# A change to a kernel

A Trainium2 kernel in raw Bass. Each change is traced through the code before it is run; then its result is given, and at the end why.

## The inputs

From the reference program:

~~~python
kernel_name = 'mk_adj_resnorm_d2_adj_r2_2b12ed'
_drawn_inputs = setup_inputs
def setup_inputs(seed: int=0):
    np.random.seed(seed)
    _w = jnp.asarray
    def _rec_inputs():
        import jax
        import jax.numpy as jnp
        _gk = jax.random.key(seed)
        x = -0.000929 + 1 * jax.random.normal(jax.random.fold_in(_gk, 1), (2048, 128), jnp.float32)
        _w = (1.0 + jnp.arange(2048, dtype=jnp.float32)) ** (-0.5)
        _w = _w / _w.mean()
        _pij = jnp.clip(0.000976562 * _w[:, None] * _w[None, :], 0.0, 1.0)
        _a = jax.random.uniform(jax.random.fold_in(_gk, 2), (2048, 2048)) < _pij
        _a = jnp.logical_or(_a, jnp.eye(2048, dtype=bool))
        _af = _a.astype(jnp.float32)
        _af = _af * jax.random.uniform(jax.random.fold_in(_gk, 3), (2048, 2048), jnp.float32, 0.05, 1)
        adj = _af
        return (x, adj)
    x, adj = _rec_inputs()
    def _L0_gnn_setup():
        import jax, jax.numpy as jnp
        import numpy as np
        N = 4096
        D = 128
        key = jax.random.key(seed)
        kx, ka, kw1, kw2 = jax.random.split(key, 4)
        x = jax.random.normal(kx, (N, D), dtype=jnp.float32)
        A = jax.random.uniform(ka, (N, N), dtype=jnp.float32)
        s = 0.05
        W1 = jax.random.normal(kw1, (D, D), dtype=jnp.float32) * s
        b1 = jnp.zeros((D,), dtype=jnp.float32)
        W2 = jax.random.normal(kw2, (D, D), dtype=jnp.float32) * s
        b2 = jnp.zeros((D,), dtype=jnp.float32)
        return {'x': x, 'A': A, 'W1': W1, 'b1': b1, 'W2': W2, 'b2': b2}
    _L0_gnn_all = _L0_gnn_setup()
    _L0_gnn_in = {k: v for k, v in _L0_gnn_all.items() if k in ('W1', 'b1', 'W2', 'b2')}
    del _L0_gnn_all
    def _L1_gnn_setup():
        import jax, jax.numpy as jnp
        import numpy as np
        N = 4096
        F_IN = 128
        FILTERS = 128
        EDGE_PROB = 0.004
        key = jax.random.key(seed)
        k_x, k_a, k_w1, k_w2, k_w3 = jax.random.split(key, 5)
        x = jax.random.normal(k_x, (N, F_IN), dtype=jnp.float32)
        A = (jax.random.uniform(k_a, (N, N)) < EDGE_PROB).astype(jnp.float32)
        scale = 1.0 / np.sqrt(F_IN)
        W1 = jax.random.normal(k_w1, (F_IN, FILTERS), dtype=jnp.float32) * scale
        W2 = jax.random.normal(k_w2, (F_IN, FILTERS), dtype=jnp.float32) * scale
        W3 = jax.random.normal(k_w3, (F_IN, FILTERS), dtype=jnp.float32) * scale
        return {'x': x, 'A': A, 'W1': W1, 'W2': W2, 'W3': W3}
    _L1_gnn_all = _L1_gnn_setup()
    _L1_gnn_in = {k: v for k, v in _L1_gnn_all.items() if k in ('W1', 'W2', 'W3')}
    del _L1_gnn_all
    return {'x': x, 'adj': adj, 'L0_gnn_W1': _L0_gnn_in['W1'], 'L0_gnn_b1': _L0_gnn_in['b1'], 'L0_gnn_W2': _L0_gnn_in['W2'], 'L0_gnn_b2': _L0_gnn_in['b2'], 'L1_gnn_W1': _L1_gnn_in['W1'], 'L1_gnn_W2': _L1_gnn_in['W2'], 'L1_gnn_W3': _L1_gnn_in['W3']}
def setup_inputs(seed=0):
    import zlib
    import numpy as np
    out = dict(_drawn_inputs(seed))
    spreads = {'L0_gnn_b1': (0.0, 0.1), 'L0_gnn_b2': (0.0, 0.1)}
    factors = {}
    for name, (base, spread) in spreads.items():
        noise = np.random.default_rng([zlib.crc32(name.encode()), seed]).standard_normal(out[name].shape)
        drawn = base * np.exp(spread * noise) if base else spread * noise
        out[name] = jnp.asarray(drawn.astype(out[name].dtype))
    for name, factor in factors.items():
        out[name] = (out[name] * factor).astype(out[name].dtype)
    return out
~~~

## The kernel

This version passes the check below.

~~~python
from contextlib import ExitStack
import concourse.bass as bass
from concourse import mybir
P = 128
N = 2048
D = 128
TILES = N // P
CHUNK = 512
CHUNKS = N // CHUNK
TPC = CHUNK // P
GROUPS = 4
STREAMED = TILES // GROUPS - 1
BLOCKS = GROUPS * STREAMED
RING = 4
HOPS = 5
NORMED = (1, 4)
WEIGHTED = (0, 2, 3, 4)
TURNED = (1, 2, 3)
POST_AT = 2
ACT_STEPS = {
    0: {2: ["evacuate"], 6: ["operand"]},
    1: {4: ["evacuate"], 10: ["operand"]},
    2: {4: ["evacuate"], 6: ["operand"]},
    3: {4: ["evacuate"], 6: ["operand"]},
    4: {4: ["evacuate"]},
}
DVE_STEPS = {
    0: {6: ["operand"]},
    1: {6: ["residual", "stats", "moments"], 8: ["apply"], 10: ["operand"]},
    2: {6: ["operand"], 7: ["products"]},
    3: {6: ["operand"], 7: ["products"]},
    4: {6: ["products"], 7: ["stats"], 8: ["moments"], 9: ["apply"]},
}
NORM_STEPS = 4
EPS = 1e-5
assert BLOCKS % RING == 0 and TPC == GROUPS == CHUNKS
F32 = mybir.dt.float32
F32R = mybir.dt.float32r
ALU = mybir.AluOpType
ACT = mybir.ActivationFunctionType
W1, W2, V1, V2, V3, B1, B2 = 0, D, 2 * D, 3 * D, 4 * D, 5 * D, 5 * D + 1
PARAMS = 5 * D + 2
def graph_layers(nc: bass.Bass, a_t, x_t, x_rows, params, out_rows):
    with ExitStack() as ctx:
        def sb(name, shape, dt=F32):
            return ctx.enter_context(nc.sbuf_tensor(name, shape, dt))
        def psum(name, shape, dt=F32):
            return ctx.enter_context(nc.psum_tensor(name, shape, dt))
        def sem(name):
            return ctx.enter_context(nc.semaphore(name))
        adj = sb("adj", [P, CHUNKS, BLOCKS, CHUNK])
        resident_high = sb("resident_high", [P, CHUNKS, GROUPS, CHUNK], F32R)
        resident_low = sb("resident_low", [P, CHUNKS, GROUPS, CHUNK], F32R)
        ring_high = sb("ring_high", [P, RING, CHUNK], F32R)
        ring_low = sb("ring_low", [P, RING, CHUNK], F32R)
        operand_high = sb("operand_high", [P, 2, TILES, D], F32R)
        operand_low = sb("operand_low", [P, 2, TILES, D], F32R)
        nodes = sb("nodes", [P, TILES, D])
        par = sb("par", [P, PARAMS])
        ident = sb("ident", [P, P])
        chunk_t = sb("chunk_t", [P, CHUNK])
        stats = sb("stats", [P, TPC, 6])
        moments = sb("moments", [P, TPC, 2])
        variance = sb("variance", [P, TPC])
        exponent = sb("exponent", [P, TPC])
        rstd = sb("rstd", [P, TPC])
        xt = nodes[:].rearrange("p t d -> p (t d)")
        staged = nodes[:].rearrange("p (j t) d -> p j (t d)", j=GROUPS)
        sums = psum("sums", [P, CHUNKS, CHUNK])
        turned = psum("turned", [P, TPC, D])
        weighted = psum("weighted", [P, TPC, D])
        first_banks = [sums[:, 1, :], sums[:, 2, :], sums[:, 3, :], turned[:].rearrange("p t d -> p (t d)")]
        adj_in = [sem(f"adj_in{n}") for n in range(BLOCKS)]
        staged_in = [sem(f"staged_in{j}") for j in range(GROUPS)]
        x_t_in = [sem(f"x_t_in{g}") for g in range(CHUNKS)]
        weights_in = sem("weights_in")
        x_in = sem("x_in")
        params_in = sem("params_in")
        ident_zero = sem("ident_zero")
        ident_ready = sem("ident_ready")
        high_ready = sem("high_ready")
        low_ready = sem("low_ready")
        block_used = sem("block_used")
        resident_high_ready = sem("resident_high_ready")
        resident_low_ready = sem("resident_low_ready")
        first_multiplied = sem("first_multiplied")
        chunk_summed = sem("chunk_summed")
        chunk_evacuated = sem("chunk_evacuated")
        post_multiplied = sem("post_multiplied")
        operand_high_ready = sem("operand_high_ready")
        taken_over = sem("taken_over")
        residual_added = sem("residual_added")
        norm_step = sem("norm_step")
        exponent_ready = sem("exponent_ready")
        rstd_ready = sem("rstd_ready")
        out_stored = sem("out_stored")
        block = ctx.enter_context(nc.Block())
        @block.sync
        def _(sp):
            def load_streamed(c, n):
                k = n // STREAMED * (STREAMED + 1) + n % STREAMED
                sp.dma_start(adj[:, c, n, :], a_t[c, :, k, :]).then_inc(adj_in[n], 16)
            def load_staged(c, j):
                sp.dma_start(staged[:, j, :], a_t[c, :, j * (STREAMED + 1) + STREAMED, :]).then_inc(staged_in[j], 16)
            sp.dma_start(par[:, W1:W1 + D], params[:, W1:W1 + D]).then_inc(weights_in, 16)
            for g in range(CHUNKS):
                part = slice(g * CHUNK, (g + 1) * CHUNK)
                sp.dma_start(xt[:, part], x_t[:, part]).then_inc(x_t_in[g], 16)
            for n in range(BLOCKS):
                load_streamed(0, n)
                if n % STREAMED == STREAMED - 1:
                    sp.wait_ge(first_multiplied, n // STREAMED + 1)
                    load_staged(0, n // STREAMED)
            sp.dma_start(par[:, W2:], params[:, W2:]).then_inc(params_in, 16)
            for c in range(1, CHUNKS):
                for n in range(BLOCKS):
                    sp.wait_ge(adj_in[n], 16 * c)
                    load_streamed(c, n)
                    if n % STREAMED == STREAMED - 1:
                        sp.wait_ge(resident_low_ready, (c - 1) * GROUPS + n // STREAMED + 1)
                        load_staged(c, n // STREAMED)
            sp.wait_ge(resident_low_ready, CHUNKS * GROUPS)
            sp.dma_start(nodes[:], x_rows).then_inc(x_in, 16)
            for c in range(CHUNKS):
                sp.wait_ge(norm_step, (CHUNKS + c + 1) * NORM_STEPS)
                sp.dma_start(out_rows[:, c * TPC:(c + 1) * TPC, :],
                             nodes[:, c * TPC:(c + 1) * TPC, :]).then_inc(out_stored, 16)
            sp.wait_ge(out_stored, 16 * CHUNKS)
        @block.gpsimd
        def _(pool):
            nc.gpsimd.memset(ident[:], 0.0).then_inc(ident_zero, 1)
            pool.wait_ge(ident_zero, 1)
            nc.gpsimd.affine_select(out=ident[:], in_=ident[:], compare_op=ALU.not_equal, fill=1.0, base=0,
                                    pattern=[[-1, P]], channel_multiplier=1).then_inc(ident_ready, 1)
            nc.gpsimd.memset(exponent[:], -0.5).then_inc(exponent_ready, 1)
            pool.wait_ge(exponent_ready, 1)
            with pool.Fori(0, len(NORMED) * CHUNKS) as n:
                pool.wait_ge(norm_step, n * NORM_STEPS + 3)
                nc.gpsimd.tensor_tensor(rstd[:], variance[:], exponent[:], ALU.pow).then_inc(rstd_ready, 1)
        @block.tensor
        def _(pe):
            def post(hop, c):
                g = hop * CHUNKS + c
                pe.wait_ge(chunk_evacuated, g + 1)
                pe.wait_ge(taken_over, CHUNKS + g)
                for t in range(TPC):
                    tile = chunk_t[:, t * P:(t + 1) * P]
                    if hop in TURNED:
                        last = nc.tensor.transpose(turned[:, t, :], tile, ident[:])
                    if hop in WEIGHTED:
                        w = {0: W2, 2: V1, 3: V2, 4: V3}[hop]
                        last = nc.tensor.matmul(weighted[:, t, :], tile, par[:, w:w + D], start=True, stop=True)
                last.then_inc(post_multiplied, 1)
            def first_product(g):
                pe.wait_ge(x_t_in[g], 16)
                for t in range(TPC):
                    k = g * TPC + t
                    last = nc.tensor.matmul(first_banks[g][:, t * D:(t + 1) * D], xt[:, k * P:(k + 1) * P],
                                            par[:, W1:W1 + D], start=True, stop=True)
                last.then_inc(first_multiplied, 1)
            def chunk(hop, c, before):
                g = hop * CHUNKS + c
                for k in range(TILES):
                    j, i = k // (STREAMED + 1), k % (STREAMED + 1)
                    if isinstance(c, int) and i == 0:
                        pe.wait_ge(taken_over, hop * CHUNKS + j + 1)
                    if k == POST_AT and before:
                        post(*before)
                    y_high, y_low = operand_high[:, hop % 2, k, :], operand_low[:, hop % 2, k, :]
                    out = sums[:, c, :]
                    if i < STREAMED:
                        n = j * STREAMED + i
                        a_high, a_low = ring_high[:, n % RING, :], ring_low[:, n % RING, :]
                        pe.wait_ge(high_ready, g * BLOCKS + n + 1)
                    else:
                        a_high, a_low = resident_high[:, c, j, :], resident_low[:, c, j, :]
                        if hop == 0:
                            pe.wait_ge(resident_high_ready, c * GROUPS + j + 1)
                    nc.tensor.matmul(out, y_high, a_high, start=(k == 0), stop=False)
                    nc.tensor.matmul(out, y_low, a_high, start=False, stop=False)
                    if i < STREAMED:
                        pe.wait_ge(low_ready, g * BLOCKS + n + 1)
                    elif hop == 0:
                        pe.wait_ge(resident_low_ready, c * GROUPS + j + 1)
                    last = nc.tensor.matmul(out, y_high, a_low, start=False, stop=(k == TILES - 1))
                    if i < STREAMED:
                        last.then_inc(block_used, 1)
                last.then_inc(chunk_summed, 1)
            pe.wait_ge(weights_in, 16)
            for g in range(CHUNKS):
                first_product(g)
            pe.wait_ge(ident_ready, 1)
            for hop in range(HOPS):
                chunk(hop, 0, (hop - 1, CHUNKS - 1) if hop else None)
                with pe.Fori(1, CHUNKS) as c:
                    chunk(hop, c, (hop, c - 1))
            post(HOPS - 1, CHUNKS - 1)
        @block.scalar
        def _(act):
            def evacuate(hop, c):
                if hop == 0:
                    act.wait_ge(params_in, 16)
                act.wait_ge(chunk_summed, hop * CHUNKS + c + 1)
                if hop <= 1:
                    b = (B1, B2)[hop]
                    nc.scalar.activation(chunk_t[:], sums[:, c, :], ACT.Relu, bias=par[:, b:b + 1]
                                         ).then_inc(chunk_evacuated, 1)
                else:
                    nc.scalar.activation(chunk_t[:], sums[:, c, :], ACT.Copy).then_inc(chunk_evacuated, 1)
            def post_step(n, hop, c):
                for step in ACT_STEPS[hop].get(n, ()):
                    if step == "evacuate":
                        evacuate(hop, c)
                    else:
                        operand_tiles(hop, c)
            def operand_tiles(hop, c):
                if hop == 1:
                    act.wait_ge(norm_step, (c + 1) * NORM_STEPS)
                    source = nodes[:, bass.ts(c, TPC), :]
                else:
                    act.wait_ge(post_multiplied, hop * CHUNKS + c + 1)
                    source = weighted[:] if hop == 0 else turned[:]
                nc.scalar.activation(operand_high[:, (hop + 1) % 2, bass.ts(c, TPC), :], source, ACT.Copy
                                     ).then_inc(operand_high_ready, 1)
            def first_tiles(g):
                act.wait_ge(first_multiplied, g + 1)
                nc.scalar.activation(operand_high[:, 0, g * TPC:(g + 1) * TPC, :], first_banks[g], ACT.Copy
                                     ).then_inc(operand_high_ready, 1)
            def chunk(hop, c, before):
                g = hop * CHUNKS + c
                for n in range(BLOCKS):
                    if before:
                        post_step(n, *before)
                    j, i = n // STREAMED, n % STREAMED
                    if hop == 0:
                        if i == 0 and not before:
                            first_tiles(j)
                        act.wait_ge(adj_in[n], 16 * c + 16)
                    if before or n >= RING:
                        act.wait_ge(block_used, g * BLOCKS + n - RING + 1)
                    nc.scalar.activation(ring_high[:, n % RING, :], adj[:, c, n, :], ACT.Copy).then_inc(high_ready, 1)
                    if hop == 0 and i == STREAMED - 1:
                        act.wait_ge(staged_in[j], 16 * c + 16)
                        nc.scalar.activation(resident_high[:, c, j, :], staged[:, j, :], ACT.Copy
                                             ).then_inc(resident_high_ready, 1)
            for hop in range(HOPS):
                chunk(hop, 0, (hop - 1, CHUNKS - 1) if hop else None)
                with act.Fori(1, CHUNKS) as c:
                    chunk(hop, c, (hop, c - 1))
            evacuate(HOPS - 1, CHUNKS - 1)
        @block.vector
        def _(dve):
            def residual(c):
                group = nodes[:, c * TPC:(c + 1) * TPC, :]
                dve.wait_ge(x_in, 16)
                dve.wait_ge(post_multiplied, CHUNKS + c + 1)
                nc.vector.tensor_tensor(group, turned[:], group, ALU.add).then_inc(residual_added, 1)
            def add_products(hop, c):
                group = nodes[:, bass.ts(c, TPC), :]
                dve.wait_ge(post_multiplied, hop * CHUNKS + c + 1)
                nc.vector.scalar_tensor_tensor(group, weighted[:], 1.0 / 3.0, group, ALU.mult, ALU.add
                                               ).then_inc(taken_over, 1)
            def norm_stats(hop, c):
                n = c if hop == 1 else c + CHUNKS
                if hop == 1:
                    dve.wait_ge(residual_added, c + 1)
                else:
                    dve.wait_ge(taken_over, (hop + 1) * CHUNKS + c + 1)
                for t in range(TPC):
                    last = nc.vector.bn_stats(stats[:, t, :], nodes[:, c * TPC + t, :])
                last.then_inc(norm_step, 1)
            def norm_moments(hop, c):
                n = c if hop == 1 else c + CHUNKS
                dve.wait_ge(norm_step, n * NORM_STEPS + 1)
                for t in range(TPC):
                    last = nc.vector.bn_aggr(moments[:, t, :], stats[:, t, :])
                last.then_inc(norm_step, 1)
                dve.wait_ge(norm_step, n * NORM_STEPS + 2)
                nc.vector.tensor_scalar(variance[:], moments[:, :, 1], EPS, None, ALU.add).then_inc(norm_step, 1)
            def norm_apply(hop, c):
                n = c if hop == 1 else c + CHUNKS
                dve.wait_ge(rstd_ready, n + 1)
                for t in range(TPC):
                    tile = nodes[:, c * TPC + t, :]
                    last = nc.vector.tensor_scalar(tile, tile, moments[:, t, 0:1], rstd[:, t:t + 1],
                                                   ALU.subtract, ALU.mult)
                last.then_inc(norm_step, 1)
            def operand_tiles(hop, c):
                dve.wait_ge(operand_high_ready, (hop + 1) * CHUNKS + c + 1)
                high, low = (o[:, (hop + 1) % 2, bass.ts(c, TPC), :] for o in (operand_high, operand_low))
                source = {0: weighted[:], 1: nodes[:, bass.ts(c, TPC), :]}.get(hop, turned[:])
                split = nc.vector.tensor_tensor(low, source, high.bitcast(F32), ALU.subtract)
                if hop < 2:
                    split.then_inc(taken_over, 1)
            def post_step(n, hop, c):
                for step in DVE_STEPS[hop].get(n, ()):
                    if step == "residual":
                        residual(c)
                    elif step == "operand":
                        operand_tiles(hop, c)
                    elif step == "products":
                        add_products(hop, c)
                    elif step == "stats":
                        norm_stats(hop, c)
                    elif step == "moments":
                        norm_moments(hop, c)
                    elif step == "apply":
                        norm_apply(hop, c)
            def first_tiles(g):
                dve.wait_ge(operand_high_ready, g + 1)
                high, low = (o[:, 0, g * TPC:(g + 1) * TPC, :] for o in (operand_high, operand_low))
                nc.vector.tensor_tensor(low, first_banks[g], high.bitcast(F32), ALU.subtract).then_inc(taken_over, 1)
            def chunk(hop, c, before):
                g = hop * CHUNKS + c
                for n in range(BLOCKS):
                    if before:
                        post_step(n, *before)
                    j, i = n // STREAMED, n % STREAMED
                    if hop == 0 and i == 0 and not before:
                        first_tiles(j)
                    dve.wait_ge(high_ready, g * BLOCKS + n + 1)
                    nc.vector.tensor_tensor(ring_low[:, n % RING, :], adj[:, c, n, :],
                                            ring_high[:, n % RING, :].bitcast(F32), ALU.subtract).then_inc(low_ready, 1)
                    if hop == 0 and i == STREAMED - 1:
                        dve.wait_ge(resident_high_ready, c * GROUPS + j + 1)
                        nc.vector.tensor_tensor(resident_low[:, c, j, :], staged[:, j, :],
                                                resident_high[:, c, j, :].bitcast(F32), ALU.subtract
                                                ).then_inc(resident_low_ready, 1)
            for hop in range(HOPS):
                chunk(hop, 0, (hop - 1, CHUNKS - 1) if hop else None)
                if hop in NORMED:
                    for c in range(1, CHUNKS):
                        chunk(hop, c, (hop, c - 1))
                else:
                    with dve.Fori(1, CHUNKS) as c:
                        chunk(hop, c, (hop, c - 1))
            for n in range(BLOCKS):
                post_step(n, HOPS - 1, CHUNKS - 1)
def kernel(x, adj, L0_gnn_W1, L0_gnn_b1, L0_gnn_W2, L0_gnn_b2, L1_gnn_W1, L1_gnn_W2, L1_gnn_W3):
    import numpy as np
    import concourse.bacc as bacc
    from concourse.bass_utils import run_bass_kernel_spmd
    x, adj = np.asarray(x), np.asarray(adj)
    arrays = {
        "a_t": adj.reshape(CHUNKS, CHUNK, TILES, P).transpose(0, 3, 2, 1),
        "x_t": x.T,
        "x_rows": x.reshape(TILES, P, D).transpose(1, 0, 2),
        "params": np.concatenate([np.asarray(L0_gnn_W1), np.asarray(L0_gnn_W2), np.asarray(L1_gnn_W1),
                                  np.asarray(L1_gnn_W2), np.asarray(L1_gnn_W3),
                                  np.asarray(L0_gnn_b1)[:, None], np.asarray(L0_gnn_b2)[:, None]], axis=1),
    }
    arrays = {name: np.ascontiguousarray(a) for name, a in arrays.items()}
    nc = bacc.Bacc("TRN2", target_bir_lowering=False, num_devices=1, dynamic_dma_scratch_size=1024)
    ins = [nc.dram_tensor(name, a.shape, F32, kind="ExternalInput").ap() for name, a in arrays.items()]
    out_rows = nc.dram_tensor("out_rows", (P, TILES, D), F32, kind="ExternalOutput").ap()
    graph_layers(nc, *ins, out_rows)
    r = run_bass_kernel_spmd(nc, [arrays], core_ids=[0])
    return np.asarray(r.results[0]["out_rows"]).transpose(1, 0, 2).reshape(N, D)
~~~

## The check

Each version is built for the chip and then run in the instruction-level simulator with its race detector on. The run must end, and the outputs must be finite and agree with the reference within bounds. A version can fail by a data race, a semaphore race, a deadlock, NaN or inf, wrong values, a read of memory that it has not written, or a refusal by the build. The simulator fills memory that was never written with NaN and refuses most reads of bytes that still belong to an earlier tile.

## Change 1, to the kernel above

~~~diff
--- before.py
+++ after.py
@@ -26,12 +26,13 @@
 }
 DVE_STEPS = {
     0: {6: ["operand"]},
-    1: {6: ["residual", "stats", "moments"], 8: ["apply"], 10: ["operand"]},
+    1: {5: ["residual"], 6: ["stats", "moments"], 8: ["apply"], 10: ["operand"]},
     2: {6: ["operand"], 7: ["products"]},
     3: {6: ["operand"], 7: ["products"]},
-    4: {6: ["products"], 7: ["stats"], 8: ["moments"], 9: ["apply"]},
+    4: {6: ["products", "stats"], 7: ["moments"], 9: ["apply"]},
 }
 NORM_STEPS = 4
+HALVES = 2
 EPS = 1e-5
 assert BLOCKS % RING == 0 and TPC == GROUPS == CHUNKS
 F32 = mybir.dt.float32
@@ -95,6 +96,10 @@
         rstd_ready = sem("rstd_ready")
         out_stored = sem("out_stored")
         block = ctx.enter_context(nc.Block())
+        half_tiles = TPC // HALVES
+        last_hop_groups = [slice(c * TPC, (c + 1) * TPC) for c in range(CHUNKS - 1)]
+        last_hop_groups += [slice(t, t + half_tiles) for t in range(TILES - TPC, TILES, half_tiles)]
+        last_banks = [weighted, turned]
         @block.sync
         def _(sp):
             def load_streamed(c, n):
@@ -121,11 +126,10 @@
                         load_staged(c, n // STREAMED)
             sp.wait_ge(resident_low_ready, CHUNKS * GROUPS)
             sp.dma_start(nodes[:], x_rows).then_inc(x_in, 16)
-            for c in range(CHUNKS):
-                sp.wait_ge(norm_step, (CHUNKS + c + 1) * NORM_STEPS)
-                sp.dma_start(out_rows[:, c * TPC:(c + 1) * TPC, :],
-                             nodes[:, c * TPC:(c + 1) * TPC, :]).then_inc(out_stored, 16)
-            sp.wait_ge(out_stored, 16 * CHUNKS)
+            for n, tiles in enumerate(last_hop_groups):
+                sp.wait_ge(norm_step, (CHUNKS + n + 1) * NORM_STEPS)
+                sp.dma_start(out_rows[:, tiles, :], nodes[:, tiles, :]).then_inc(out_stored, 16)
+            sp.wait_ge(out_stored, 16 * len(last_hop_groups))
         @block.gpsimd
         def _(pool):
             nc.gpsimd.memset(ident[:], 0.0).then_inc(ident_zero, 1)
@@ -134,9 +138,15 @@
                                     pattern=[[-1, P]], channel_multiplier=1).then_inc(ident_ready, 1)
             nc.gpsimd.memset(exponent[:], -0.5).then_inc(exponent_ready, 1)
             pool.wait_ge(exponent_ready, 1)
-            with pool.Fori(0, len(NORMED) * CHUNKS) as n:
+            whole_groups = len(NORMED) * CHUNKS - 1
+            with pool.Fori(0, whole_groups) as n:
                 pool.wait_ge(norm_step, n * NORM_STEPS + 3)
                 nc.gpsimd.tensor_tensor(rstd[:], variance[:], exponent[:], ALU.pow).then_inc(rstd_ready, 1)
+            for half in range(HALVES):
+                part = slice(half * half_tiles, (half + 1) * half_tiles)
+                pool.wait_ge(norm_step, (whole_groups + half) * NORM_STEPS + 3)
+                nc.gpsimd.tensor_tensor(rstd[:, part], variance[:, part], exponent[:, part], ALU.pow
+                                        ).then_inc(rstd_ready, 1)
         @block.tensor
         def _(pe):
             def post(hop, c):
@@ -194,7 +204,14 @@
                 chunk(hop, 0, (hop - 1, CHUNKS - 1) if hop else None)
                 with pe.Fori(1, CHUNKS) as c:
                     chunk(hop, c, (hop, c - 1))
-            post(HOPS - 1, CHUNKS - 1)
+            pe.wait_ge(taken_over, HOPS * CHUNKS + CHUNKS - 1)
+            for half in range(HALVES):
+                pe.wait_ge(chunk_evacuated, HOPS * CHUNKS + half)
+                for t in range(half_tiles):
+                    k = half * half_tiles + t
+                    last = nc.tensor.matmul(last_banks[half][:, t, :], chunk_t[:, k * P:(k + 1) * P],
+                                            par[:, V3:V3 + D], start=True, stop=True)
+                last.then_inc(post_multiplied, 1)
         @block.scalar
         def _(act):
             def evacuate(hop, c):
@@ -247,7 +264,10 @@
                 chunk(hop, 0, (hop - 1, CHUNKS - 1) if hop else None)
                 with act.Fori(1, CHUNKS) as c:
                     chunk(hop, c, (hop, c - 1))
-            evacuate(HOPS - 1, CHUNKS - 1)
+            act.wait_ge(chunk_summed, HOPS * CHUNKS)
+            for half in range(HALVES):
+                part = slice(half * half_tiles * P, (half + 1) * half_tiles * P)
+                nc.scalar.activation(chunk_t[:, part], sums[:, CHUNKS - 1, part], ACT.Copy).then_inc(chunk_evacuated, 1)
         @block.vector
         def _(dve):
             def residual(c):
@@ -260,30 +280,24 @@
                 dve.wait_ge(post_multiplied, hop * CHUNKS + c + 1)
                 nc.vector.scalar_tensor_tensor(group, weighted[:], 1.0 / 3.0, group, ALU.mult, ALU.add
                                                ).then_inc(taken_over, 1)
-            def norm_stats(hop, c):
-                n = c if hop == 1 else c + CHUNKS
-                if hop == 1:
-                    dve.wait_ge(residual_added, c + 1)
-                else:
-                    dve.wait_ge(taken_over, (hop + 1) * CHUNKS + c + 1)
-                for t in range(TPC):
-                    last = nc.vector.bn_stats(stats[:, t, :], nodes[:, c * TPC + t, :])
+            def norm_stats(tiles):
+                for t, tile in enumerate(tiles):
+                    last = nc.vector.bn_stats(stats[:, t, :], nodes[:, tile, :])
                 last.then_inc(norm_step, 1)
-            def norm_moments(hop, c):
-                n = c if hop == 1 else c + CHUNKS
+            def norm_moments(n, tiles, at=0):
                 dve.wait_ge(norm_step, n * NORM_STEPS + 1)
-                for t in range(TPC):
-                    last = nc.vector.bn_aggr(moments[:, t, :], stats[:, t, :])
+                for t in range(len(tiles)):
+                    last = nc.vector.bn_aggr(moments[:, at + t, :], stats[:, t, :])
                 last.then_inc(norm_step, 1)
                 dve.wait_ge(norm_step, n * NORM_STEPS + 2)
-                nc.vector.tensor_scalar(variance[:], moments[:, :, 1], EPS, None, ALU.add).then_inc(norm_step, 1)
-            def norm_apply(hop, c):
-                n = c if hop == 1 else c + CHUNKS
+                nc.vector.tensor_scalar(variance[:, at:at + len(tiles)], moments[:, at:at + len(tiles), 1], EPS, None,
+                                        ALU.add).then_inc(norm_step, 1)
+            def norm_apply(n, tiles, at=0):
                 dve.wait_ge(rstd_ready, n + 1)
-                for t in range(TPC):
-                    tile = nodes[:, c * TPC + t, :]
-                    last = nc.vector.tensor_scalar(tile, tile, moments[:, t, 0:1], rstd[:, t:t + 1],
-                                                   ALU.subtract, ALU.mult)
+                for t, tile in enumerate(tiles):
+                    t += at
+                    last = nc.vector.tensor_scalar(nodes[:, tile, :], nodes[:, tile, :], moments[:, t, 0:1],
+                                                   rstd[:, t:t + 1], ALU.subtract, ALU.mult)
                 last.then_inc(norm_step, 1)
             def operand_tiles(hop, c):
                 dve.wait_ge(operand_high_ready, (hop + 1) * CHUNKS + c + 1)
@@ -301,11 +315,14 @@
                     elif step == "products":
                         add_products(hop, c)
                     elif step == "stats":
-                        norm_stats(hop, c)
-                    elif step == "moments":
-                        norm_moments(hop, c)
-                    elif step == "apply":
-                        norm_apply(hop, c)
+                        if hop == 1:
+                            dve.wait_ge(residual_added, c + 1)
+                        else:
+                            dve.wait_ge(taken_over, (hop + 1) * CHUNKS + c + 1)
+                        norm_stats(range(c * TPC, (c + 1) * TPC))
+                    else:
+                        n = c if hop == 1 else CHUNKS + c
+                        {"moments": norm_moments, "apply": norm_apply}[step](n, range(c * TPC, (c + 1) * TPC))
             def first_tiles(g):
                 dve.wait_ge(operand_high_ready, g + 1)
                 high, low = (o[:, 0, g * TPC:(g + 1) * TPC, :] for o in (operand_high, operand_low))
@@ -334,8 +351,18 @@
                 else:
                     with dve.Fori(1, CHUNKS) as c:
                         chunk(hop, c, (hop, c - 1))
-            for n in range(BLOCKS):
-                post_step(n, HOPS - 1, CHUNKS - 1)
+            first = len(NORMED) * CHUNKS - 1
+            groups = [range(t.start, t.stop) for t in last_hop_groups[-HALVES:]]
+            for half, tiles in enumerate(groups):
+                added = nodes[:, tiles.start:tiles.stop, :]
+                dve.wait_ge(post_multiplied, HOPS * CHUNKS + half)
+                nc.vector.scalar_tensor_tensor(added, last_banks[half][:, 0:half_tiles, :], 1.0 / 3.0, added,
+                                               ALU.mult, ALU.add).then_inc(taken_over, 1)
+                dve.wait_ge(taken_over, (HOPS + 1) * CHUNKS + half)
+                norm_stats(tiles)
+                norm_moments(first + half, tiles, half * half_tiles)
+            for half, tiles in enumerate(groups):
+                norm_apply(first + half, tiles, half * half_tiles)
 def kernel(x, adj, L0_gnn_W1, L0_gnn_b1, L0_gnn_W2, L0_gnn_b2, L1_gnn_W1, L1_gnn_W2, L1_gnn_W3):
     import numpy as np
     import concourse.bacc as bacc
~~~

### Trace

1. The diff, in order.
- `DVE_STEPS`: hop 1 "residual" moves from 6 to 5; hop 4 becomes products and stats at 6, moments at 7, apply at 9. `HALVES = 2`.
- New `half_tiles` = 2. `last_hop_groups` = slices 0:4, 4:8, 8:12, 12:14, 14:16. `last_banks` = weighted, turned.
- SP: five output stores, gated on `norm_step`.
- Pool: the loop shrinks to 7 trips, then two half `pow` instructions on `rstd`.
- PE tail: two half posts into `weighted` and `turned`, in place of `post(4, 3)`.
- ACT tail: two half evacuations of `sums[:, 3, :]` into `chunk_t`.
- DVE: the norm helpers take tile ranges, and `norm_moments` and `norm_apply` an offset `at`; the tail has two loops, stats and moments for both halves, then apply for both halves.

2. Hop 1 residual at step 5. Can DVE wait on something that needs its own later work? `residual` waits for `post_multiplied` ≥ 4+c+1. PE posts at k=2, after blocks 0 and 1, and needs `chunk_evacuated`; ACT evacuates at step 4, before its block 4. ACT's block 3 needs `block_used` of g*12+0, which is the previous chunk only. DVE has finished blocks 0 to 4 by step 5. The post's `taken_over` wait, 8+c, is met by the previous hop-1 operand step, or by hop 0's last when c=0. No cycle arises. `turned` stays held until the operand step at 10 increments `taken_over`.

3. Hop 4 stats now follow products at the same step. Do the stats read `nodes` before the add lands? The branch keeps `dve.wait_ge(taken_over, (hop + 1) * CHUNKS + c + 1)`: for c=0 that is 21, and the counts before it are 4 first tiles plus 4 per hop for hops 0 to 3, making 20, so this add gives 21. The read is ordered. `bn_aggr` waits for n*4+1: n=4 gives 17, and hop 1 left 16, so stats bring 17. The count fits.

4. PE tail. `pe.wait_ge(taken_over, HOPS * CHUNKS + CHUNKS - 1)` is 23: 20 plus three hop-4 products (c=0..2). That is reached, and it frees `weighted`. `turned` was last read by hop 3's operand work, on ACT and then on DVE. DVE's operand step waits on ACT's `operand_high_ready`, and the later hop-4 `taken_over` increments come from the same in-order DVE queue. The waits `HOPS * CHUNKS + half` are 20 and 21 on `chunk_evacuated`; 19 evacuations precede the tail (hops 0 to 3 give 16, hop 4 gives 3), so each half supplies its own count. `post_multiplied` likewise goes 19 to 20 to 21, and DVE waits for 20 and 21.

5. Can the tail collide in PSUM? PE writes half 1 into `turned` while DVE may read half 0 from `weighted`. Each is [128, 4, 128] fp32, 2 KiB, one bank each. The Trainium skill's PSUM page makes a collision a matter of one bank and quadrant, and these are different banks. ACT reads `sums[:, 3, :]` after `chunk_summed` ≥ 20, when PE has finished that bank. ACT's half 1 writes columns 256:512 of `chunk_t` while PE reads columns 0:256. The earlier PE read of `chunk_t`, in the post of (4, 2), precedes the final chunk's sum on PE, whose matmuls complete in program order. This place closes.

6. The `norm_step` count up to the tail. One group gives four increments: stats, `bn_aggr`, variance, apply. Hop 1 runs four groups (c=3 as `before` in hop 2's chunk 0), and hop 4 runs c=0..2 in chunks 1..3. That is 7 groups, so DVE enters the tail at 28. `first = len(NORMED) * CHUNKS - 1` is 7, which matches.

7. Tail loop, half 0. The add raises `taken_over` to 24 and the wait is `(HOPS + 1) * CHUNKS + half` = 24. `norm_stats` brings `norm_step` to 29. `norm_moments(7, ...)` waits for 29, `bn_aggr` gives 30, it waits for 30, variance gives 31. Pool waits for (7+0)*4+3 = 31 and runs the first half `pow`, so `rstd_ready` becomes 8. All of half 0's steps proceed, except that apply is left for the second loop.

8. Tail loop, half 1. Does the count still match n=8? The add raises `taken_over` to 25 and its wait is 25. `norm_stats` adds one to 31, giving 32. Then `norm_moments(first + half, ...)` with n=8 executes `dve.wait_ge(norm_step, n * NORM_STEPS + 1)`, which is 33. The value is 32. The missing increment is half 0's apply, `last.then_inc(norm_step, 1)` in `norm_apply`, and it sits in the second `for half, tiles in enumerate(groups)` loop, after this wait on the same DVE stream.

9. Could any other engine supply the increment? `norm_step` is incremented in `norm_stats`, `norm_moments` (twice) and `norm_apply`, all under `@block.vector`. SP, Pool and ACT only wait on it. No semaphore is cleared. DVE therefore stands at 33 with no further increment possible.

10. Who else stands still: Pool's second half waits for (7+1)*4+3 = 35; SP's fifth store waits for (4+4+1)*4 = 36. Neither is ever reached. SP's fourth store waits for 32, which half 1's stats satisfies instead of half 0's apply, so tiles 12 and 13 would leave un-normalised. Does that race before the hang? The store reads `nodes[:, 12:14, :]` after half 0's add, which DVE itself awaited through `taken_over`; the conflicting write, apply, is never issued. That mistake shows only behind the blocked wait.

11. Other tail buffers: `stats[:, 0:2]` is rewritten by half 1 only after the wait for 30, so half 0's `bn_aggr` has read it. `moments`, `variance` and `rstd` use disjoint columns 0:2 and 2:4. DVE's new operands are SBUF slices, with `weighted` or `turned` the single PSUM input of each add.

12. Weighing: steps 2 to 5 and 11 yield no fault. Step 8's wait is certain on every schedule, because the increment it needs lies later on the same in-order stream. The early store of step 10 is a second fault, but its colliding write never starts. The forecast is a hang: DVE waits for `norm_step` 33 at 32, with Pool and SP waiting behind it.

Verdict before the run: it deadlocks (chance of passing: 2 in 100).

### Result

The version deadlocked.

~~~text
DeadlockException: Deadlock detected!
simulate(): machine quiescent with 13 timeline(s) still parked — deadlock:
  Core 0: DVE waits for an instruction of its own.
  The program has branches, so an instruction said to be still to come may never run.
  Core 0: DVE is stuck at I-3365 (BNStatsAggregate, kernel.py:290): norm_step (Sem137) is 32 and must be >= 33. DVE I-3366 (BNStatsAggregate, kernel.py:290) would add 1, but comes 1 instruction after this wait, on the same engine; 3 more instructions would add to it.
  Core 0: SP is stuck at I-185 (DMACopy, kernel.py:131): norm_step (Sem137) is 32 and must be >= 36. DVE I-3366 (BNStatsAggregate, kernel.py:290) would add
~~~

## Trying a fix

Step 8 found this: DVE's `norm_step` (Sem137) wait at I-3365 sees 32 and needs 33; half 0's apply comes later. SP's 36 is step 10's fifth store; its line is cut. Deferring apply requires recounted waits: DVE 32 and 33, Pool 34, SP 35.

~~~diff
--- before.py
+++ after.py
@@ -128,5 +128,6 @@
             sp.dma_start(nodes[:], x_rows).then_inc(x_in, 16)
             for n, tiles in enumerate(last_hop_groups):
-                sp.wait_ge(norm_step, (CHUNKS + n + 1) * NORM_STEPS)
+                deferred = NORM_STEPS - 1 if n == CHUNKS - 1 else 0
+                sp.wait_ge(norm_step, (CHUNKS + n + 1) * NORM_STEPS + deferred)
                 sp.dma_start(out_rows[:, tiles, :], nodes[:, tiles, :]).then_inc(out_stored, 16)
             sp.wait_ge(out_stored, 16 * len(last_hop_groups))
@@ -145,5 +146,5 @@
             for half in range(HALVES):
                 part = slice(half * half_tiles, (half + 1) * half_tiles)
-                pool.wait_ge(norm_step, (whole_groups + half) * NORM_STEPS + 3)
+                pool.wait_ge(norm_step, (whole_groups + half) * NORM_STEPS + 3 - half)
                 nc.gpsimd.tensor_tensor(rstd[:, part], variance[:, part], exponent[:, part], ALU.pow
                                         ).then_inc(rstd_ready, 1)
@@ -285,10 +286,10 @@
                     last = nc.vector.bn_stats(stats[:, t, :], nodes[:, tile, :])
                 last.then_inc(norm_step, 1)
-            def norm_moments(n, tiles, at=0):
-                dve.wait_ge(norm_step, n * NORM_STEPS + 1)
+            def norm_moments(n, tiles, at=0, deferred=0):
+                dve.wait_ge(norm_step, n * NORM_STEPS + 1 - deferred)
                 for t in range(len(tiles)):
                     last = nc.vector.bn_aggr(moments[:, at + t, :], stats[:, t, :])
                 last.then_inc(norm_step, 1)
-                dve.wait_ge(norm_step, n * NORM_STEPS + 2)
+                dve.wait_ge(norm_step, n * NORM_STEPS + 2 - deferred)
                 nc.vector.tensor_scalar(variance[:, at:at + len(tiles)], moments[:, at:at + len(tiles), 1], EPS, None,
                                         ALU.add).then_inc(norm_step, 1)
@@ -361,5 +362,5 @@
                 dve.wait_ge(taken_over, (HOPS + 1) * CHUNKS + half)
                 norm_stats(tiles)
-                norm_moments(first + half, tiles, half * half_tiles)
+                norm_moments(first + half, tiles, half * half_tiles, half)
             for half, tiles in enumerate(groups):
                 norm_apply(first + half, tiles, half * half_tiles)
~~~

From 28, the tail now counts 29 to 31 for half 0, 32 to 34 for half 1, then 35 and 36 for the two applies. Pool waits for 31 and 34, and SP for 35 and 36, so each store follows its own apply. The deferred apply stays. Half 1's statistics still wait behind half 0's `bn_aggr`, and `moments` and `rstd` use separate columns. The remaining risk is a tail fault that the deadlock hid; passing is likely. Chance of passing: 92 in 100.

The patched version passed the check.

The run confirms that the recounted waits end the deadlock and that the outputs pass; it was not run on a chip. The patch cures the fault: every changed wait now names the increment it stands for. It gives up nothing of the change, since both applies still follow both halves' statistics, and adds no new wait. The fourth store's threshold was never run alone, so that hunk is not proven by itself. Calling `norm_apply` in the first loop would also fit the old counts, but it would take back the deferral; it was not run.

## Why change 1 failed

The rule comes from the code: a wait on an in-order engine needs its increments from instructions that do not sit behind it. A second rule covers the fourth store: a wait for at least a count is met by whichever increment reaches it, so the count must include the write that the reader needs.

In the kernel before the change, every group's apply came before the next group's stats, so waits that counted `NORM_STEPS` for each finished group, plus the steps of the current one, kept both rules.

A chip would hang too, not run: the Trainium skill's page on debugging hangs names an unsatisfiable semaphore wait as a cause.

The trace in hindsight. The forecast was right, and step 8 decided it.

The message bears out step 9: the increments still to come are on DVE. Its "3 more instructions" fit half 1's variance and the two applies. It also bears out step 10: SP already stands at the fifth store, so the fourth store's wait had been met by half 1's stats, ahead of half 0's apply. That store of tiles 12 and 13 is a real second fault, hidden by the deadlock; its effect alone was not run. The patched version lacks it, since that store now waits for the count of half 0's apply. Step 10's Pool wait for 35 is not in the printed part of the message.

To carry over. When a loop body that raises one semaphore several times per group is split so that one increment moves to a later loop, recount every absolute wait on that semaphore, on the engine itself and on those that follow it: one wait may be unreachable and another met by the wrong increment.
